# A change to a kernel

A Trainium2 kernel in Tile. Each change is traced through the code before it is run; then its result is given, and at the end why.

## The inputs

The reference program's inputs, by name, type and shape:

~~~text
x: float32 [8, 192, 64, 64]
L0_conv_w1: float32 [24, 192]
L0_conv_b1: float32 [24]
L0_conv_a1: float32 [1]
L0_conv_w2: float32 [24, 192]
L0_conv_b2: float32 [24]
L0_conv_a2: float32 [1]
L0_conv_wa: float32 [192, 192]
L0_conv_ba: float32 [192]
L0_conv_aa: float32 [1]
L1_conv_m0: float32 [192, 3, 1]
L1_conv_m1: float32 [192, 3, 3]
L1_conv_m2: float32 [192, 3, 3]
L1_conv_m3: float32 [192, 1, 3]
L1_conv_b0: float32 [192, 3, 1]
L1_conv_b1: float32 [192, 3, 1]
L1_conv_b2: float32 [192, 3, 1]
L1_conv_b3: float32 [192, 1, 1]
L1_conv_f0: float32 [192, 3, 1]
L1_conv_f1: float32 [192, 3, 1]
L1_conv_f2: float32 [192, 3, 1]
~~~

## The kernel

This version passes the check below.

~~~python
from collections import deque
from contextlib import ExitStack
import concourse.bass as bass
import concourse.tile as tile
from concourse import mybir
from concourse.masks import make_identity
from concourse._compat import with_exitstack
F32 = mybir.dt.float32
AF = mybir.ActivationFunctionType
ALU = mybir.AluOpType
AX = mybir.AxisListType
PSUM = bass.MemoryType.PSUM
@with_exitstack
def kernel_body(
    ctx: ExitStack,
    tc: tile.TileContext,
    x: bass.AP,
    w1t: bass.AP,
    b1: bass.AP,
    a1: bass.AP,
    w2t: bass.AP,
    b2: bass.AP,
    a2: bass.AP,
    wat: bass.AP,
    ba: bass.AP,
    aa: bass.AP,
    m0: bass.AP,
    m1: bass.AP,
    m2: bass.AP,
    m3: bass.AP,
    c0: bass.AP,
    c1: bass.AP,
    c2: bass.AP,
    c3: bass.AP,
    f0: bass.AP,
    f1: bass.AP,
    f2: bass.AP,
    out: bass.AP,
):
    nc = tc.nc
    B, C, H, W = x.shape
    N = H * W
    CR = w1t.shape[1]
    F = 512
    NB = N // F
    NC = NB // 2
    R = C // 3
    STEPS = 16
    IMG = NB * STEPS
    LEAD = STEPS + 6
    last = B * IMG
    xv = x.rearrange("b (r g) y z -> b r g (y z)", g=3)
    ov = out.rearrange("b (r g) y z -> b r g (y z)", g=3)
    const = ctx.enter_context(tc.tile_pool(name="const", bufs=1))
    xpool = ctx.enter_context(tc.tile_pool(name="xpool", bufs=3))
    xin = ctx.enter_context(tc.tile_pool(name="xin", bufs=2))
    vpool = ctx.enter_context(tc.tile_pool(name="vpool", bufs=NC + 2))
    fold = ctx.enter_context(tc.tile_pool(name="fold", bufs=1))
    kpool = ctx.enter_context(tc.tile_pool(name="kpool", bufs=2))
    work = ctx.enter_context(tc.tile_pool(name="work", bufs=1))
    small = ctx.enter_context(tc.tile_pool(name="small", bufs=2))
    dens = ctx.enter_context(tc.tile_pool(name="dens", bufs=1))
    ps_sc = ctx.enter_context(tc.tile_pool(name="ps_sc", bufs=1, space=PSUM))
    ps_mx = ctx.enter_context(tc.tile_pool(name="ps_mx", bufs=1, space=PSUM))
    ps_b = ctx.enter_context(tc.tile_pool(name="ps_b", bufs=1, space=PSUM))
    turns = []
    for i in range(2):
        turn = ps_b.tile([128, 2, F], F32, tag=f"b{i}", name=f"b{i}")
        turns.append(turn)
    ctx.enter_context(tc.manual_schedule())
    def load(t, b, c):
        for s in range(2):
            at = s * N // 2 + c * F
            nc.sync.dma_start(out=t[R * s : R * s + R], in_=xv[b, :, :, at : at + F])
    xi = {}
    free = {"xi": 2, "xc": 3}
    def visit(b, c, what):
        free["xi"] -= 1
        t = xin.tile([128, 3, F], F32, tag="xi", name=f"xi_{what}_{b}_{c}")
        load(t, b, c)
        xi[what, b, c] = t
    def leave(b, c, what):
        free["xi"] += 1
        xi.pop((what, b, c))
    visit(0, 0, "st")
    visit(0, 1, "st")
    ident = const.tile([128, 128], F32, name="ident")
    make_identity(nc, ident)
    gavg = const.tile([128, 128], F32, name="gavg")
    gq = gavg.rearrange("p (s a b) -> p s a b", s=2, b=2)
    idq = ident.rearrange("p (s a b) -> p s a b", s=2, b=2)
    gs = const.tile([128, R // 2], F32, name="gs")
    nc.vector.tensor_tensor(gs, idq[:, 0, :, 0], idq[:, 0, :, 1], ALU.add)
    nc.vector.tensor_tensor(gs, gs, idq[:, 1, :, 0], ALU.add)
    nc.vector.tensor_tensor(gs, gs, idq[:, 1, :, 1], ALU.add)
    nc.vector.tensor_scalar(gs, gs, 0.25, None, ALU.mult)
    for s in range(2):
        for i in range(2):
            nc.vector.tensor_copy(gq[:, s, :, i], gs)
    slope = const.tile([128, 3], F32, name="slope")
    for i, a in enumerate((a1, a2, aa)):
        nc.scalar.dma_start(out=slope[:, i : i + 1], in_=a.partition_broadcast(128))
    nslope = const.tile([128, 3], F32, name="nslope")
    nc.vector.tensor_scalar(nslope, slope, -1.0, None, ALU.mult)
    w1r = const.tile([128, 3, 128], F32, name="w1r")
    w2r = const.tile([128, 3, 128], F32, name="w2r")
    wa_sb = const.tile([128, 3, C], F32, name="wa_sb")
    bq = const.tile([128, 2], F32, name="bq")
    bk = const.tile([128, 2], F32, name="bk")
    ba_row = const.tile([128, C], F32, name="ba_row")
    one_row = const.tile([128, 128], F32, name="one_row")
    for t in (w1r, w2r, bq, ba_row, one_row):
        nc.vector.memset(t, 0.0)
    nc.vector.memset(one_row[0:1], 1.0)
    nc.vector.memset(one_row[R : R + 1], 1.0)
    nc.vector.tensor_reduce(out=bk[:, 0:1], in_=ident[:, CR::32], axis=AX.X, op=ALU.add)
    for k in range(4):
        nc.scalar.dma_start(out=bq[32 * k : 32 * k + CR, 0:1], in_=b1.unsqueeze(1))
        nc.scalar.dma_start(out=bk[32 * k : 32 * k + CR, 0:1], in_=b2.unsqueeze(1))
    for t in (bq, bk):
        nc.vector.tensor_scalar(t[:, 1:2], t[:, 0:1], -1.0, None, ALU.mult)
    bufs = []
    for i in range(17):
        buf = dens.tile([128, 2 * F], F32, tag=f"d{i}", name=f"d{i}")
        bufs.append(buf)
    st = bufs[0]
    s1 = st[:, 0 : 3 * CR].rearrange("p (g o) -> p g o", g=3)
    s2 = st[:, 3 * CR : 6 * CR].rearrange("p (g o) -> p g o", g=3)
    sa = st[:, 6 * CR : 6 * CR + 3 * C].rearrange("p (g o) -> p g o", g=3)
    sb = st[:, 6 * CR + 3 * C : 6 * CR + 4 * C]
    for s in range(2):
        p = slice(R * s, R * s + R)
        nc.scalar.dma_start(out=s1[p], in_=w1t.rearrange("(r g) o -> r g o", g=3))
        nc.scalar.dma_start(out=s2[p], in_=w2t.rearrange("(r g) o -> r g o", g=3))
        nc.scalar.dma_start(out=sa[p], in_=wat.rearrange("(r g) o -> r g o", g=3))
        nc.scalar.dma_start(out=sb[R * s : R * s + 1], in_=ba.unsqueeze(0))
    for k in range(4):
        at = slice(32 * k, 32 * k + CR)
        nc.vector.tensor_copy(w1r[:, :, at], s1)
        p = slice(R * (k % 2), R * (k % 2) + R)
        nc.vector.tensor_copy(w2r[p, :, at], s2[p])
    for g in range(3):
        nc.vector.tensor_copy(
            wa_sb[:, g, :].rearrange("p (h r) -> p h r", h=3),
            sa[:, g, :].rearrange("p (r h) -> p h r", h=3),
        )
    for s in range(2):
        p = slice(R * s, R * s + 1)
        nc.vector.tensor_copy(
            ba_row[p].rearrange("p (h r) -> p h r", h=3),
            sb[p].rearrange("p (r h) -> p h r", h=3),
        )
    negmax = const.tile([128, 4, 128], F32, name="negmax")
    nc.gpsimd.memset(negmax, 0.0)
    mm = const.tile([128, 3, 24], F32, name="mm")
    cb = const.tile([128, 3, 10], F32, name="cb")
    ff = const.tile([128, 3, 9], F32, name="ff")
    for src, dst, at, n in (
        (m0, mm, 0, 3), (m1, mm, 3, 9), (m2, mm, 12, 9), (m3, mm, 21, 3),
        (c0, cb, 0, 3), (c1, cb, 3, 3), (c2, cb, 6, 3), (c3, cb, 9, 1),
        (f0, ff, 0, 3), (f1, ff, 3, 3), (f2, ff, 6, 3),
    ):
        for s in range(2):
            nc.scalar.dma_start(
                out=dst[R * s : R * s + R, :, at : at + n],
                in_=src.rearrange("(r g) i j -> r g (i j)", g=3),
            )
    wsp = const.tile([128, 3, 24], F32, name="wsp")
    tf = const.tile([128, 3, 9], F32, name="tf")
    la = const.tile([128, 3, 3], F32, name="la")
    lb = const.tile([128, 3, 3], F32, name="lb")
    lc = const.tile([128, 3, 9], F32, name="lc")
    sp = bufs[1][:, 0:432].rearrange("p (a g n) -> p a g n", a=6, g=3)
    e = sp[:, 0]
    nc.vector.scalar_tensor_tensor(e, mm, -1.0, mm, ALU.mult, ALU.max)
    nc.scalar.activation(e, e, AF.Exp, scale=-1.0)
    d = sp[:, 1]
    nc.vector.tensor_scalar(d, e, 2.0, None, ALU.add)
    nc.vector.reciprocal(d, d)
    s = sp[:, 2]
    nc.vector.tensor_tensor(s, e, d, ALU.mult)
    z = sp[:, 3]
    nc.vector.tensor_tensor(z, s, s, ALU.mult)
    p = sp[:, 4]
    nc.vector.tensor_scalar(p, z, 1.0 / 15.0, None, ALU.mult)
    for k in (13.0, 11.0, 9.0, 7.0, 5.0, 3.0):
        nc.vector.scalar_tensor_tensor(p, p, 1.0 / k, z, ALU.add, ALU.mult)
    nc.vector.scalar_tensor_tensor(p, p, 1.0, s, ALU.add, ALU.mult)
    nc.vector.tensor_scalar(d, mm, 0.0, None, ALU.max)
    nc.vector.scalar_tensor_tensor(wsp, p, 2.0, d, ALU.mult, ALU.add)
    nc.scalar.activation(tf, ff, AF.Tanh)
    q = sp[:, 5, :, 0:3]
    nc.vector.tensor_copy(lb, cb[:, :, 3:6])
    for j in range(3):
        w1j = wsp[:, :, 3 + j : 12 : 3]
        nc.vector.tensor_tensor(
            lc[:, :, j::3], w1j, tf[:, :, j : j + 1].to_broadcast([128, 3, 3]), ALU.mult
        )
        nc.vector.tensor_tensor(
            q, w1j, cb[:, :, j : j + 1].to_broadcast([128, 3, 3]), ALU.mult
        )
        nc.vector.tensor_tensor(lb, lb, q, ALU.add)
        dst = q if j else la
        nc.vector.tensor_tensor(
            dst, w1j, wsp[:, :, j : j + 1].to_broadcast([128, 3, 3]), ALU.mult
        )
        if j:
            nc.vector.tensor_tensor(la, la, q, ALU.add)
    wx = const.tile([128, 3, 2, 3], F32, name="wx")
    bx = const.tile([128, 2, 3, 2, 3], F32, name="bx")
    nc.vector.tensor_copy(wx[:, :, 0, :], wsp[:, :, 0:3])
    nc.vector.tensor_copy(wx[:, :, 1, :], la)
    for i, k in enumerate((-0.5, 0.5)):
        nc.vector.scalar_tensor_tensor(
            bx[:, i, :, 0, :], wsp[:, :, 0:3], k, cb[:, :, 0:3], ALU.mult, ALU.add
        )
        nc.vector.scalar_tensor_tensor(bx[:, i, :, 1, :], la, k, lb, ALU.mult, ALU.add)
    due = {}
    now = [0]
    def at(t, fn, cost=0.0, act=0.0):
        due.setdefault(max(t, now[0]), []).append((fn, cost, act))
    credit = {"DVE": 0.0, "ACT": 0.0}
    units = deque()
    jobs = deque()
    guest = [0]
    stream = [False]
    loads = deque()
    def job(parts, first=False):
        hold = max(k for k, _, _, _, reads in parts if reads)
        (jobs.appendleft if first else jobs.append)((hold, parts))
    def misc():
        return turns[(now[0] // STEPS + 1) % 2]
    def request(kind, fn):
        loads.append((kind, fn))
    def run_due(t):
        todo = due.get(t, [])
        i = 0
        while i < len(todo):
            fn, cost, act = todo[i]
            fn()
            credit["DVE"] -= cost
            credit["ACT"] -= act
            i += 1
        due.pop(t, None)
    def work_off(t, rate):
        now[0] = t
        run_due(t)
        while jobs and guest[0] <= t:
            hold, parts = jobs[0]
            p = t % STEPS
            if stream[0] and (p < 3 or p + hold > STEPS - 2):
                break
            jobs.popleft()
            guest[0] = t + hold
            for k, fn, cost, act, _ in parts:
                at(t + k, fn, cost, act)
            run_due(t)
        held = set()
        for kind, fn in list(loads):
            if free[kind] > 0 and kind not in held:
                loads.remove((kind, fn))
                fn()
            else:
                held.add(kind)
        density_step(t, rate)
    stats = {}
    norms = {}
    def norm_stat(key, k, src):
        if key not in stats:
            stats[key] = small.tile(
                [128, 24, 6], F32, tag="st", bufs=3, name=f"st_{key[0]}_{key[1]}"
            )
        nc.vector.bn_stats(stats[key][:, k, :], src)
    def norm_end(key, n, t, then=None):
        nm = f"{key[0]}_{key[1]}"
        cell = {}
        def first():
            mv = cell["mv"] = small.tile([128, 2], F32, tag="mv", name=f"mv_{nm}")
            nc.vector.bn_aggr(mv, stats.pop(key)[:, 0:n, :])
        def mean():
            pm = cell["pm"] = misc()
            nc.tensor.matmul(pm[:, 0, 0:2], lhsT=gavg, rhs=cell["mv"], start=True, stop=True)
        def second():
            mv, pm = cell["mv"], cell["pm"]
            res = cell["res"] = small.tile([128, 2], F32, tag="nrm", bufs=4, name=f"nrm_{nm}")
            nc.vector.tensor_copy(res, pm[:, 0, 0:2])
            dv = cell["dv"] = small.tile([128, 2], F32, tag="dv", name=f"dv_{nm}")
            nc.vector.tensor_tensor(dv[:, 0:1], mv[:, 0:1], res[:, 0:1], ALU.subtract)
            nc.vector.tensor_tensor(dv[:, 0:1], dv[:, 0:1], dv[:, 0:1], ALU.mult)
            nc.vector.tensor_copy(dv[:, 1:2], dv[:, 0:1])
        def variance():
            pm = cell["pm"]
            nc.tensor.matmul(pm[:, 1, 0:2], lhsT=gavg, rhs=cell["dv"], start=True, stop=True)
        def third():
            res, pm = cell["res"], cell["pm"]
            ve = cell["ve"] = small.tile([128, 1], F32, tag="ve", name=f"ve_{nm}")
            nc.vector.tensor_tensor(ve, res[:, 1:2], pm[:, 1, 0:1], ALU.add)
            nc.vector.tensor_scalar(ve, ve, 1e-5, None, ALU.add)
            at(now[0] + 1, root, 0.0, 2.8)
            at(now[0] + 2, fourth, 1.5)
        def root():
            sq = cell["sq"] = small.tile([128, 1], F32, tag="sq", name=f"sq_{nm}")
            nc.scalar.activation(sq, cell["ve"], AF.Sqrt)
        def fourth():
            res, ve, sq = cell["res"], cell["ve"], cell["sq"]
            rq = small.tile([128, 1], F32, tag="rq", name=f"rq_{nm}")
            nc.vector.reciprocal(rq, sq)
            nc.vector.tensor_tensor(rq, rq, ve, ALU.mult)
            nc.vector.tensor_tensor(rq, rq, sq, ALU.add)
            nc.vector.tensor_scalar(rq, rq, 0.5, None, ALU.mult)
            nc.vector.reciprocal(res[:, 1:2], rq)
            norms[key] = res
            if key[1] == 1:
                nmr = small.tile([128, 1], F32, tag="nmr", name=f"nmr_{nm}")
                nc.vector.scalar_tensor_tensor(
                    nmr, res[:, 0:1], -1.0, res[:, 1:2], ALU.mult, ALU.mult
                )
                wn = small.tile([128, 3, 2, 3], F32, tag="wn", name=f"wn_{nm}")
                nc.vector.tensor_scalar(wn, wx, res[:, 1:2], None, ALU.mult)
                bn = small.tile([128, 2, 3, 2, 3], F32, tag="bn", name=f"bn_{nm}")
                for i in range(2):
                    nc.vector.scalar_tensor_tensor(
                        bn[:, i].rearrange("p a b c -> p (a b c)"),
                        wx.rearrange("p a b c -> p (a b c)"), nmr,
                        bx[:, i].rearrange("p a b c -> p (a b c)"), ALU.mult, ALU.add,
                    )
                norms[key] = wn, bn
            if then:
                then()
        def begin():
            job([
                (0, mean, 0.0, 0.0, True), (1, second, 0.8, 0.0, True),
                (2, variance, 0.0, 0.0, True), (3, third, 0.4, 0.0, True),
            ])
        at(t, first, 0.4)
        at(t + 1, begin)
    wf = {}
    def weights(b, then):
        res = norms[b, 0]
        cell = {}
        def scale():
            for k, src, n in (("q", w1r, 2), ("k", w2r, 1), ("v", wa_sb, 1)):
                d = wf[k, b] = fold.tile(
                    [128, 3, src.shape[2]], F32, tag=f"w{k}", bufs=n, name=f"w{k}_{b}"
                )
                nc.scalar.activation(d, src, AF.Copy, scale=res[:, 1:2])
            mb = cell["mb"] = fold.tile([128, 128], F32, tag="mb", name=f"mb_{b}")
            nc.vector.tensor_copy(mb, res[:, 0:1].to_broadcast([128, 128]))
        def products():
            pf = cell["pf"] = misc()
            p = slice(0, R)
            for g in range(3):
                nc.tensor.matmul(
                    pf[:, 0, 0:2], lhsT=wf["q", b][p, g, :], rhs=res[p, 0:2],
                    start=g == 0, stop=g == 2,
                )
            for g in range(3):
                nc.tensor.matmul(
                    pf[:, 0, 2:4], lhsT=wf["k", b][:, g, :], rhs=res[:, 0:2],
                    start=g == 0, stop=g == 2,
                )
            for g in range(3):
                nc.tensor.matmul(
                    pf[:, 1, 0:C], lhsT=cell["mb"][p], rhs=wf["v", b][p, g, :],
                    start=g == 0, stop=g == 2,
                )
        def offsets():
            pf = cell["pf"]
            for k, src, at_, n in (("bq", bq, 0, 2), ("bk", bk, 2, 1)):
                d = wf[k, b] = fold.tile([128, 2], F32, tag=k, bufs=n, name=f"{k}_{b}")
                nc.vector.tensor_tensor(
                    d[:, 0:1], src[:, 0:1], pf[:, 0, at_ : at_ + 1], ALU.subtract
                )
                nc.vector.tensor_scalar(d[:, 1:2], d[:, 0:1], -1.0, None, ALU.mult)
            d = wf["ba", b] = fold.tile([128, C], F32, tag="ba", name=f"ba_{b}")
            nc.vector.tensor_tensor(d, ba_row, pf[:, 1, 0:C], ALU.subtract)
            then()
        at(now[0] + 1, scale, 0.3, 2.0)
        at(now[0] + 3, lambda: job([
            (0, products, 0.0, 0.0, True), (1, offsets, 1.0, 0.0, True),
        ]))
    kt = {}
    vt = {}
    qt = {}
    def prelu(dst, src, nm, bias, nslope):
        n = 1
        for k in src.shape[1:]:
            n *= k
        parts = []
        def first():
            for i in range(2):
                u = work.tile([128, 768], F32, tag=f"pr{i}", name=f"pr{i}_{nm}")
                parts.append(u)
            for u, sign, k in zip(parts, (1.0, -1.0), (0, 1)):
                u = u[bias[1], 0:n] if bias else u[:, 0:n]
                if len(src.shape) == 3:
                    u = u.rearrange("p (a n) -> p a n", a=src.shape[1])
                if bias:
                    nc.scalar.activation(
                        u, src, AF.Relu, bias=bias[0][bias[1], k : k + 1], scale=sign
                    )
                else:
                    nc.scalar.activation(u, src, AF.Relu, scale=sign)
        def last():
            for i, d in enumerate(dst):
                m = n // len(dst)
                a, c_ = (
                    u[bias[1] if bias else slice(0, 128), m * i : m * i + m] for u in parts
                )
                if len(d.shape) == 3:
                    a, c_ = (u.rearrange("p (a n) -> p a n", a=d.shape[1]) for u in (a, c_))
                nc.vector.scalar_tensor_tensor(d, c_, nslope, a, ALU.mult, ALU.add)
        return first, last
    def keys(b, c, what, done=None):
        t = xi[what, b, c]
        cell = {}
        def begin():
            if b not in kt:
                kt[b] = kpool.tile([128, N // 4], F32, tag="k", name=f"k_{b}")
            pk = misc()
            for g in range(3):
                nc.tensor.matmul(
                    pk[:, 0, :], lhsT=wf["k", b][:, g, :], rhs=t[:, g, :], start=g == 0, stop=g == 2
                )
            p = slice(64 * (c % 2), 64 * (c % 2) + 64)
            u = (c // 2) * F
            cell["first"], cell["last"] = prelu(
                [kt[b][p, u : u + F]], pk[p, 0, :], f"k_{b}_{c}", (wf["bk", b], p), nslope[p, 1:2]
            )
            if done:
                done()
        job([
            (0, begin, 0.0, 0.0, True), (1, lambda: cell["first"](), 0.0, 1.4, True),
            (2, lambda: cell["last"](), 0.75, 0.0, False),
        ])
    def queries(b, c, what, done=None):
        t = xi[what, b, c]
        every = slice(0, 128)
        cell = {}
        def begin():
            q = qt[b, c] = work.tile([128, 2, F], F32, tag="q", bufs=2, name=f"q_{b}_{c}")
            pq = cell["pq"] = misc()
            for g in range(3):
                for s in range(2):
                    p = slice(R * s, R * s + R)
                    nc.tensor.matmul(
                        pq[:, s, :], lhsT=wf["q", b][p, g, :], rhs=t[p, g, :],
                        start=g == 0, stop=g == 2,
                    )
            for s in range(2):
                half(s)
            if done:
                done()
        def half(s):
            cell[s] = prelu(
                [qt[b, c][:, s, :]], cell["pq"][:, s, :], f"q_{b}_{c}_{s}", (wf["bq", b], every),
                nslope[:, 0:1],
            )
        job([
            (0, begin, 0.0, 0.0, True),
            (1, lambda: cell[0][0](), 0.0, 1.4, True), (2, lambda: cell[0][1](), 0.75, 0.0, False),
            (2, lambda: cell[1][0](), 0.0, 1.4, True), (3, lambda: cell[1][1](), 0.75, 0.0, False),
        ])
    def values(b, c, i, what, done=None):
        t = xi[what, b, c]
        cell = {}
        def begin():
            if (b, c) not in vt:
                v = vt[b, c] = vpool.tile([128, 2, 4, C + 1], F32, tag="v", name=f"v_{b}_{c}")
                nc.gpsimd.memset(v[:, :, :, C : C + 1], 1.0)
            v = vt[b, c]
            pv = misc()
            for j in range(2):
                k = 2 * i + j
                for g in range(4):
                    for s in range(2):
                        p = slice(R * s, R * s + R)
                        nc.tensor.matmul(
                            pv[:, s, j * C : j * C + C],
                            lhsT=t[p, g, k * 128 : k * 128 + 128] if g < 3 else one_row[p],
                            rhs=wf["v", b][p, g, :] if g < 3 else wf["ba", b][p],
                            start=g == 0, stop=g == 3,
                        )
            cell["first"], cell["last"] = prelu(
                [v[:, s, 2 * i : 2 * i + 2, 0:C] for s in range(2)],
                pv[:, :, 0 : 2 * C], f"v_{b}_{c}_{i}", None, nslope[:, 2:3],
            )
            if done:
                done()
        job([
            (0, begin, 0.0, 0.0, True), (1, lambda: cell["first"](), 0.0, 1.62, True),
            (2, lambda: cell["last"](), 1.2, 0.0, False),
        ])
    rowmax = {}
    def tile_of(q, n, j):
        a = (n % 2) * 256 + (j % 2) * 128
        return q[:, j // 2, a : a + 128]
    def max_step(m):
        b, n, i = m // IMG, m % IMG // STEPS, m % STEPS
        if b >= B:
            return
        if i == 0:
            rowmax[b, n] = small.tile([128, 4, 4], F32, tag="rm", bufs=3, name=f"rm_{b}_{n}")
        j, k = divmod(i, 4)
        sc = ps_mx.tile([128, 2, F], F32, tag="mx", name=f"mx_{b}_{n}_{i}")
        for s in range(2):
            g = 2 * (k % 2) + s
            r = slice(32 * g, 32 * g + CR)
            u = (k // 2) * F
            nc.tensor.matmul(
                sc[:, s, :], lhsT=tile_of(qt[b, n // 2], n, j)[r], rhs=kt[b][r, u : u + F],
                start=True, stop=True,
            )
        nc.vector.tensor_reduce(
            out=rowmax[b, n][:, j, k : k + 1], in_=sc, axis=AX.XY, op=ALU.max
        )
        if i == STEPS - 1:
            max_end(b, n)
    def max_end(b, n):
        rm = small.tile([128, 4], F32, tag="rn", name=f"rn_{b}_{n}")
        nm = negmax
        cell = {}
        def collect():
            nc.vector.tensor_reduce(
                out=rm, in_=rowmax.pop((b, n)), axis=AX.X, op=ALU.max, negate=True
            )
            nc.vector.tensor_copy(nm[:, :, CR::32], rm.unsqueeze(2).to_broadcast([128, 4, 4]))
        def turn():
            pt = cell["pt"] = misc()
            for t in range(4):
                nc.tensor.transpose(pt[:, 0, t * 128 : (t + 1) * 128], nm[:, t, :], ident)
        def add():
            u = (n % 2) * 256
            q = qt[b, n // 2][:, :, u : u + 256]
            nc.vector.tensor_tensor(
                q, q, cell["pt"][:, 0, :].rearrange("p (s t) -> p s t", s=2), ALU.add
            )
        def begin():
            job([(0, turn, 0.0, 0.0, True), (1, add, 0.7, 0.0, True)], first=True)
        at(now[0], collect, 0.4)
        at(now[0] + 1, begin)
    ex = {}
    acc = {}
    xc = {}
    loaded = {}
    def scores(t):
        b, n, p = t // IMG, t % IMG // STEPS, t % STEPS
        sc = ps_sc.tile([128, 2, F], F32, tag="sc", name=f"sc_{b}_{n}_{p}")
        e = ex[t] = work.tile([128, 2, F], F32, tag="e", bufs=2, name=f"e_{b}_{n}_{p}")
        u = (n % 2) * 256
        for s in range(2):
            g = 2 * (p % 2) + s
            r = slice(32 * g, 32 * g + CR + 1)
            k = (p // 2) * 128
            nc.tensor.matmul(
                sc[:, s, :], lhsT=kt[b][r, k : k + 128], rhs=qt[b, n // 2][r, :, u : u + 256],
                start=True, stop=True,
            )
        return lambda: nc.scalar.activation(e, sc, AF.Exp)
    def attend(t):
        b, n, p = t // IMG, t % IMG // STEPS, t % STEPS
        if p == 0:
            acc[b, n] = turns[(b * NB + n) % 2].rearrange("p a (j c) -> p (a j) c", j=2)
        a, e = acc[b, n], ex.pop(t)
        v = vt[b, 2 * (p // 8) + p % 2]
        for s in range(2):
            for j in range(4):
                nc.tensor.matmul(
                    a[:, j, 0 : C + 1], lhsT=e[:, s, j * 128 : j * 128 + 128],
                    rhs=v[:, s, p // 2 % 4, :],
                    start=p == 0 and s == 0 and j % 2 == 0, stop=p == STEPS - 1 and s == 1,
                    skip_group_check=True,
                )
        if p == STEPS - 1:
            finish(b, n, t)
    def finish(b, n, t):
        a = acc.pop((b, n))
        rc = small.tile([128, 4], F32, tag="rc", name=f"rc_{b}_{n}")
        o = work.tile([128, 2, 3, 2, R], F32, tag="o", name=f"o_{b}_{n}")
        cell = {}
        def invert():
            nc.vector.reciprocal(rc, a[:, :, C])
        def evacuate():
            for j in range(4):
                dst = o[:, j % 2, :, j // 2, :]
                src = a[:, j, 0:C].rearrange("p (g r) -> p g r", g=3)
                if j % 2:
                    nc.vector.tensor_scalar(dst, src, rc[:, j : j + 1], None, ALU.mult)
                else:
                    nc.scalar.activation(dst, src, AF.Copy, scale=rc[:, j : j + 1])
        def turn():
            po = cell["po"] = misc().rearrange("p a (j c) -> p (a j) c", j=2)
            for k in range(2):
                for g in range(3):
                    nc.tensor.transpose(
                        po[:, g, k * 128 : k * 128 + 128],
                        o[:, k, g].rearrange("p s r -> p (s r)"), ident,
                    )
        u = slice((n % 4) * 256, (n % 4) * 256 + 256)
        def residual():
            xcc = xc[b, n // 4]
            nc.vector.tensor_tensor(xcc[:, :, u], xcc[:, :, u], cell["po"][:, 0:3, :], ALU.add)
            at(now[0] + 1, stat, 1.3)
        def stat():
            for g in range(3):
                norm_stat((b, 1), 3 * n + g, xc[b, n // 4][:, g, u])
            if n == NB - 1:
                norm_end((b, 1), 3 * NB, now[0] + 1, lambda: density(b))
        def begin():
            if now[0] >= loaded.get((b, n // 4), 2 * last):
                job([(0, turn, 0.0, 0.0, True), (1, residual, 1.0, 0.0, True)], first=True)
            else:
                at(now[0] + 1, begin)
        at(t + 1, invert, 0.2)
        at(t + 2, evacuate, 0.85, 0.85)
        at(t + 4, begin)
    ACT_RATE = 3.2
    COST = {"DVE": 1.22, "ACT": 1.23, "TANH": 1.05}
    zs = {}
    class Unit:
        def __init__(self, b, c, g, s):
            self.key = b, c, g, s
            self.at = {}
            self.buf = {}
            self.todo = {"DVE": deque(), "ACT": deque()}
            self.left = {"l": 6, "t": 9, "z": 1}
            self.held = {"l": 0, "t": 0, "z": 0}
            add = self.add
            for i in range(3):
                add("ACT", ("t", 0, i), [], self.tanh0, makes="t")
                add("ACT", ("l", 1, i), [], self.linear, makes="l")
            for i in range(3):
                for j in range(3):
                    add(
                        "DVE", ("mix", i, j), [("t", 0, j), ("l", 1, i)], self.mix,
                        frees=("t", 0, j) if i == 2 else None,
                    )
                add("ACT", ("t", 1, i), [("mix", i, 2)], self.tanh, makes="t")
            for i in range(3):
                add("DVE", ("gate", 1, i), [("t", 1, i)], self.gate, frees=("t", 1, i))
            for i in range(3):
                add("ACT", ("l", 2, i), [("gate", 1, 0)], self.scaled, makes="l")
                for j in (1, 2):
                    add("DVE", ("add", 2, i, j), [("gate", 1, j), ("l", 2, i)], self.more)
                add("ACT", ("t", 2, i), [("add", 2, i, 2)], self.tanh, makes="t")
            for i in range(3):
                add("DVE", ("gate", 2, i), [("t", 2, i)], self.gate, frees=("t", 2, i))
            add("ACT", ("l", 3, 0), [("gate", 2, 0)], self.scaled, makes="z")
            for j in (1, 2):
                add("DVE", ("add", 3, 0, j), [("gate", 2, j), ("l", 3, 0)], self.more)
        def add(self, eng, name, after, fn, makes=None, frees=None):
            self.todo[eng].append((name, after, fn, makes, frees))
        def name(self, k):
            return "_".join(str(i) for i in (*k, *self.key))
        def take(self, k, kind):
            self.left[kind] -= 1
            self.held[kind] += 1
            self.buf[k] = bufs.pop(0)
            if kind == "z":
                zs[self.key] = self.buf[k]
        def give(self, k):
            self.held[k[0]] -= 1
            bufs.append(self.buf[k])
        def src(self):
            b, c, g, s = self.key
            return xc[b, c][:, g, :]
        def tanh0(self, k):
            b, c, g, s = self.key
            wn, bn = norms[b, 1]
            i = k[2]
            nc.scalar.activation(
                self.buf[k], self.src(), AF.Tanh, bias=bn[:, s, g, 0, i : i + 1],
                scale=wn[:, g, 0, i : i + 1],
            )
        def linear(self, k):
            b, c, g, s = self.key
            wn, bn = norms[b, 1]
            i = k[2]
            nc.scalar.activation(
                self.buf[k], self.src(), AF.Identity, bias=bn[:, s, g, 1, i : i + 1],
                scale=wn[:, g, 1, i : i + 1],
            )
        def tanh(self, k):
            nc.scalar.activation(self.buf[k], self.buf["l", k[1], k[2]], AF.Tanh)
        def scaled(self, k):
            g = self.key[2]
            n, i = k[1], k[2]
            w = 3 + 9 * (n - 1) + 3 * i
            nc.scalar.activation(
                self.buf[k], self.buf["l", n - 1, 0], AF.Identity,
                bias=cb[:, g, 3 * n + i : 3 * n + i + 1], scale=wsp[:, g, w : w + 1],
            )
        def stt(self, dst, src, factor):
            nc.vector.scalar_tensor_tensor(dst, src, factor, dst, ALU.mult, ALU.add)
        def mix(self, k):
            g, i, j = self.key[2], k[1], k[2]
            self.stt(self.buf["l", 1, i], self.buf["t", 0, j], lc[:, g, 3 * i + j : 3 * i + j + 1])
        def gate(self, k):
            g, n, i = self.key[2], k[1], k[2]
            f = 3 * n + i
            self.stt(self.buf["l", n, i], self.buf["t", n, i], tf[:, g, f : f + 1])
        def more(self, k):
            g, n, i, j = self.key[2], *k[1:]
            w = 3 + 9 * (n - 1) + 3 * i + j
            self.stt(self.buf["l", n, i], self.buf["l", n - 1, j], wsp[:, g, w : w + 1])
            if (n, i, j) == (2, 2, 2):
                for q in range(3):
                    self.give(("l", 1, q))
            if (n, j) == (3, 2):
                for q in range(3):
                    self.give(("l", 2, q))
                b, c, g, s = self.key
                if s == 1:
                    ending(b, c, g)
        def need(self):
            most = dict(self.left, t=max(0, min(self.left["t"], 1 - self.held["t"])))
            return sum(most.values())
        def step(self, eng, t, older):
            todo = self.todo[eng]
            while todo and credit[eng] > 0:
                name, after, fn, makes, frees = todo[0]
                if any(self.at.get(a, t) >= t for a in after if eng == "ACT" or a[0] in "lt"):
                    return
                if makes and len(bufs) <= sum(u.need() for u in older) + len(endings):
                    return
                todo.popleft()
                if makes:
                    self.take(name, makes)
                fn(name)
                self.at[name] = t
                if frees:
                    self.give(frees)
                credit[eng] -= COST["TANH" if name[0] == "t" and name[1] else eng]
    def density_step(t, rate):
        credit["DVE"] = min(credit["DVE"] + rate, 2 * rate)
        act = ACT_RATE if t < last else rate
        credit["ACT"] = min(credit["ACT"] + act, act)
        for eng in ("ACT", "DVE"):
            for n in range(min(3, len(units))):
                units[n].step(eng, t, list(units)[:n])
        while units and not units[0].todo["DVE"]:
            units.popleft()
    def density(b):
        for c in range(2):
            for g in range(3):
                for s in range(2):
                    units.append(Unit(b, c, g, s))
    endings = []
    def ending(b, c, g):
        z = [zs.pop((b, c, g, i)) for i in range(2)]
        cell = {}
        def total():
            if not bufs:
                at(now[0] + 1, total)
                return
            endings.pop()
            t = now[0]
            s = cell["s"] = bufs.pop(0)
            nc.gpsimd.tensor_tensor(s, z[0], z[1], ALU.add)
            at(t + 2, signs, 0.0, 1.1)
            at(t + 4, sigmoids, 0.0, 4.7)
            at(t + 6, size, 0.0, 1.1)
            at(t + 7, store, 1.3)
        def signs():
            s = cell["s"]
            nc.scalar.activation(s, s, AF.Sign, scale=-1.0)
            for i in range(2):
                nc.gpsimd.tensor_tensor(z[i], z[i], s, ALU.mult)
            bufs.append(s)
        def sigmoids():
            for i in range(2):
                nc.scalar.activation(z[i], z[i], AF.Sigmoid)
            nc.gpsimd.tensor_tensor(z[0], z[1], z[0], ALU.subtract)
            bufs.append(z[1])
        def size():
            nc.scalar.activation(z[0], z[0], AF.Abs)
        def store():
            x_ = xc[b, c][:, g, :]
            nc.vector.scalar_tensor_tensor(x_, z[0], 1e-6, x_, ALU.max, ALU.add)
            bufs.append(z[0])
            for i in range(2):
                k = i * N // 2 + c * 2 * F
                nc.sync.dma_start(
                    out=ov[b, :, g, k : k + 2 * F], in_=x_[R * i : R * i + R]
                )
            if g == 2:
                xc.pop((b, c))
                free["xc"] += 1
        endings.append(0)
        at(now[0] + 1, total)
    def look(b, c, t, then):
        def begin():
            visit(b, c, "st")
            for g in range(3):
                at(now[0] + 3 + 2 * g, lambda g=g: stat(g), 0.7)
        def stat(g):
            norm_stat((b, 0), 3 * c + g, xi["st", b, c][:, g, :])
            if g == 2:
                leave(b, c, "st")
                then()
        at(t, lambda: request("xi", begin))
    def use(b, c, what, t, k, q, v):
        left = [k + q + 2 * v]
        def done():
            left[0] -= 1
            if not left[0]:
                leave(b, c, what)
        def begin():
            visit(b, c, what)
            at(now[0] + 4, work)
        def work():
            if k:
                keys(b, c, what, done)
            if q:
                queries(b, c, what, done)
            if v:
                for i in range(2):
                    values(b, c, i, what, done)
        at(t, lambda: request("xi", begin))
    def prepare(b, t):
        seen = []
        def then():
            seen.append(0)
            if len(seen) == NC:
                norm_end((b, 0), 3 * NC, now[0] + 1, lambda: weights(b, normed))
        def normed():
            for c in range(NC):
                use(b, c, "kv", max(now[0], t + 56 + 12 * c), 1, 0, c < 2)
            use(b, 0, "q", t + 97, 0, 1, 0)
        for c in range(NC):
            look(b, c, t + 4 + 12 * c, then)
        for c in (2, 3):
            use(b, c, "v", t + 112 + 6 * (c - 2), 0, 0, 1)
    def within(b, t):
        for c in range(1, NC):
            use(b, c, "q", t + 32 * (c - 1), 0, 1, 0)
        for c in range(2):
            def fetch(c=c):
                free["xc"] -= 1
                t = xpool.tile([128, 3, 2, F], F32, tag="xc", name=f"xc_{b}_{c}")
                for i in range(2):
                    load(t[:, :, i, :], b, 2 * c + i)
                xc[b, c] = t.rearrange("p g a n -> p g (a n)")
                loaded[b, c] = now[0] + 4
            at(t + 64 * c + 6, lambda fetch=fetch: request("xc", fetch))
    for c in range(NC):
        if c >= 2:
            visit(0, c, "st")
        for g in range(3):
            norm_stat((0, 0), 3 * c + g, xi["st", 0, c][:, g, :])
        leave(0, c, "st")
    def settle():
        while jobs or any(k <= now[0] + 8 for k in due):
            work_off(now[0], 0.0)
            now[0] += 1
    norm_end((0, 0), 3 * NC, 0, lambda: weights(0, lambda: None))
    settle()
    for c in range(NC):
        use(0, c, "kv", now[0], 1, c == 0, 1)
        settle()
    for m in range(LEAD):
        max_step(m)
        settle()
    assert not due and not loads
    now[0] = 0
    guest[0] = 0
    stream[0] = True
    RATE = 4.5
    scores(0)()
    for t in range(last):
        b = t // IMG
        if t % IMG == 0:
            within(b, t)
            if b + 1 < B:
                prepare(b + 1, t)
        now[0] = t
        run = scores(t + 1) if t + 1 < last else None
        max_step(t + LEAD)
        if run:
            run()
        attend(t)
        work_off(t, RATE - 1.215)
    t = last
    while due or units or jobs or loads:
        work_off(t, RATE)
        t += 1
def kernel(**inputs):
    import numpy as _np
    import concourse.bacc as _bacc
    import concourse.tile as _tile
    from concourse import mybir as _mybir
    from concourse.bass_utils import run_bass_kernel_spmd as _run
    given = [
        ("x", inputs["x"]),
        ("w1t", inputs["L0_conv_w1"].T),
        ("b1", inputs["L0_conv_b1"]),
        ("a1", inputs["L0_conv_a1"]),
        ("w2t", inputs["L0_conv_w2"].T),
        ("b2", inputs["L0_conv_b2"]),
        ("a2", inputs["L0_conv_a2"]),
        ("wat", inputs["L0_conv_wa"].T),
        ("ba", inputs["L0_conv_ba"]),
        ("aa", inputs["L0_conv_aa"]),
    ]
    for name in ("m0", "m1", "m2", "m3", "b0", "b1", "b2", "b3", "f0", "f1", "f2"):
        given.append((f"den_{name}", inputs[f"L1_conv_{name}"]))
    nc = _bacc.Bacc("TRN2", target_bir_lowering=False, num_devices=1)
    arrays, args = {}, []
    for name, a in given:
        a = _np.ascontiguousarray(a)
        arrays[f"in_{name}_dram"] = a
        args.append(nc.dram_tensor(f"in_{name}_dram", a.shape, _mybir.dt.from_np(a.dtype), kind="ExternalInput").ap())
    shape, dtype = (inputs["x"].shape, "float32")
    dt = _mybir.dt.from_np(_np.dtype(dtype))
    args.append(nc.dram_tensor("out_0_dram", shape, dt, kind="ExternalOutput").ap())
    with _tile.TileContext(nc) as tc:
        kernel_body(tc, *args)
    r = _run(nc, [arrays], core_ids=[0])
    return r.results[0]["out_0_dram"]
~~~

## The check

Each version is built for the chip and then run in the instruction-level simulator with its race detector on. The run must end, and the outputs must be finite and agree with the reference within bounds. A version can fail by a data race, a semaphore race, a deadlock, NaN or inf, wrong values, a read of memory that it has not written, or a refusal by the build. The simulator fills memory that was never written with NaN and refuses most reads of bytes that still belong to an earlier tile. Tile gives a tile its slot at its first write; tiles of one tag take their slots in the order in which the code first writes them, while other ready work may be reordered; a deadlock over slots is found when the kernel is built.

## Change 1, to the kernel above

~~~diff
--- before.py
+++ after.py
@@ -54,7 +54,7 @@
     const = ctx.enter_context(tc.tile_pool(name="const", bufs=1))
     xpool = ctx.enter_context(tc.tile_pool(name="xpool", bufs=3))
     xin = ctx.enter_context(tc.tile_pool(name="xin", bufs=2))
-    vpool = ctx.enter_context(tc.tile_pool(name="vpool", bufs=NC + 2))
+    vpool = ctx.enter_context(tc.tile_pool(name="vpool", bufs=1))
     fold = ctx.enter_context(tc.tile_pool(name="fold", bufs=1))
     kpool = ctx.enter_context(tc.tile_pool(name="kpool", bufs=2))
     work = ctx.enter_context(tc.tile_pool(name="work", bufs=1))
@@ -217,8 +217,8 @@
         nc.vector.scalar_tensor_tensor(bx[:, i, :, 1, :], la, k, lb, ALU.mult, ALU.add)
     due = {}
     now = [0]
-    def at(t, fn, cost=0.0, act=0.0):
-        due.setdefault(max(t, now[0]), []).append((fn, cost, act))
+    def at(t, fn, cost=0.0, act=0.0, pe=0.0):
+        due.setdefault(max(t, now[0]), []).append((fn, cost, act, pe))
     credit = {"DVE": 0.0, "ACT": 0.0}
     units = deque()
     jobs = deque()
@@ -226,7 +226,7 @@
     stream = [False]
     loads = deque()
     def job(parts, first=False):
-        hold = max(k for k, _, _, _, reads in parts if reads)
+        hold = max(p[0] + p[5] for p in parts)
         (jobs.appendleft if first else jobs.append)((hold, parts))
     def misc():
         return turns[(now[0] // STEPS + 1) % 2]
@@ -236,24 +236,28 @@
         todo = due.get(t, [])
         i = 0
         while i < len(todo):
-            fn, cost, act = todo[i]
+            fn, cost, act, pe = todo[i]
             fn()
-            credit["DVE"] -= cost
-            credit["ACT"] -= act
+            credit["DVE"] += pe - cost
+            credit["ACT"] += pe - act
             i += 1
         due.pop(t, None)
     def work_off(t, rate):
         now[0] = t
         run_due(t)
         while jobs and guest[0] <= t:
-            hold, parts = jobs[0]
             p = t % STEPS
-            if stream[0] and (p < 3 or p + hold > STEPS - 2):
+            fits = [
+                k for k, (hold, _) in enumerate(jobs)
+                if not stream[0] or (p >= 4 and p + hold < STEPS)
+            ]
+            if not fits:
                 break
-            jobs.popleft()
+            hold, parts = jobs[fits[0]]
+            del jobs[fits[0]]
             guest[0] = t + hold
-            for k, fn, cost, act, _ in parts:
-                at(t + k, fn, cost, act)
+            for k, fn, cost, act, pe, _ in parts:
+                at(t + k, fn, cost, act, pe)
             run_due(t)
         held = set()
         for kind, fn in list(loads):
@@ -329,8 +333,8 @@
                 then()
         def begin():
             job([
-                (0, mean, 0.0, 0.0, True), (1, second, 0.8, 0.0, True),
-                (2, variance, 0.0, 0.0, True), (3, third, 0.4, 0.0, True),
+                (0, mean, 0.0, 0.0, 0.4, 0), (1, second, 0.8, 0.0, 0.0, 0),
+                (2, variance, 0.0, 0.0, 0.4, 0), (3, third, 0.4, 0.0, 0.0, 1),
             ])
         at(t, first, 0.4)
         at(t + 1, begin)
@@ -377,10 +381,15 @@
             then()
         at(now[0] + 1, scale, 0.3, 2.0)
         at(now[0] + 3, lambda: job([
-            (0, products, 0.0, 0.0, True), (1, offsets, 1.0, 0.0, True),
+            (0, products, 0.0, 0.0, 2.0, 0), (1, offsets, 1.0, 0.0, 0.0, 1),
         ]))
     kt = {}
     vt = {}
+    vtiles = []
+    for i in range(NC + 2):
+        v = vpool.tile([128, 2, 4, C + 1], F32, tag=f"v{i}", name=f"v{i}")
+        nc.gpsimd.memset(v[:, :, :, C : C + 1], 1.0)
+        vtiles.append(v)
     qt = {}
     def prelu(dst, src, nm, bias, nslope):
         n = 1
@@ -430,8 +439,8 @@
             if done:
                 done()
         job([
-            (0, begin, 0.0, 0.0, True), (1, lambda: cell["first"](), 0.0, 1.4, True),
-            (2, lambda: cell["last"](), 0.75, 0.0, False),
+            (0, begin, 0.0, 0.0, 2.6, 0), (1, lambda: cell["first"](), 0.0, 1.4, 0.0, 0),
+            (2, lambda: cell["last"](), 0.75, 0.0, 0.0, -1),
         ])
     def queries(b, c, what, done=None):
         t = xi[what, b, c]
@@ -457,18 +466,16 @@
                 nslope[:, 0:1],
             )
         job([
-            (0, begin, 0.0, 0.0, True),
-            (1, lambda: cell[0][0](), 0.0, 1.4, True), (2, lambda: cell[0][1](), 0.75, 0.0, False),
-            (2, lambda: cell[1][0](), 0.0, 1.4, True), (3, lambda: cell[1][1](), 0.75, 0.0, False),
-        ])
+            (0, begin, 0.0, 0.0, 2.6, 0), (1, lambda: cell[0][0](), 0.0, 1.4, 0.0, 0),
+            (2, lambda: cell[0][1](), 0.75, 0.0, 0.0, 0),
+            (2, lambda: cell[1][0](), 0.0, 1.4, 0.0, 0),
+            (3, lambda: cell[1][1](), 0.75, 0.0, 0.0, -1),
+        ], first=True)
     def values(b, c, i, what, done=None):
         t = xi[what, b, c]
         cell = {}
         def begin():
-            if (b, c) not in vt:
-                v = vt[b, c] = vpool.tile([128, 2, 4, C + 1], F32, tag="v", name=f"v_{b}_{c}")
-                nc.gpsimd.memset(v[:, :, :, C : C + 1], 1.0)
-            v = vt[b, c]
+            v = vt[b, c] = vtiles[(NC * b + c) % len(vtiles)]
             pv = misc()
             for j in range(2):
                 k = 2 * i + j
@@ -488,8 +495,8 @@
             if done:
                 done()
         job([
-            (0, begin, 0.0, 0.0, True), (1, lambda: cell["first"](), 0.0, 1.62, True),
-            (2, lambda: cell["last"](), 1.2, 0.0, False),
+            (0, begin, 0.0, 0.0, 2.8, 0), (1, lambda: cell["first"](), 0.0, 1.62, 0.0, 0),
+            (2, lambda: cell["last"](), 1.2, 0.0, 0.0, -1),
         ])
     rowmax = {}
     def tile_of(q, n, j):
@@ -536,7 +543,7 @@
                 q, q, cell["pt"][:, 0, :].rearrange("p (s t) -> p s t", s=2), ALU.add
             )
         def begin():
-            job([(0, turn, 0.0, 0.0, True), (1, add, 0.7, 0.0, True)], first=True)
+            job([(0, turn, 0.0, 0.0, 0.8, 0), (1, add, 0.7, 0.0, 0.0, 1)], first=True)
         at(now[0], collect, 0.4)
         at(now[0] + 1, begin)
     ex = {}
@@ -576,25 +583,25 @@
     def finish(b, n, t):
         a = acc.pop((b, n))
         rc = small.tile([128, 4], F32, tag="rc", name=f"rc_{b}_{n}")
-        o = work.tile([128, 2, 3, 2, R], F32, tag="o", name=f"o_{b}_{n}")
+        o = [
+            work.tile([128, 3, 2, R], F32, tag=f"o{k}", name=f"o{k}_{b}_{n}") for k in range(2)
+        ]
         cell = {}
         def invert():
             nc.vector.reciprocal(rc, a[:, :, C])
-        def evacuate():
-            for j in range(4):
-                dst = o[:, j % 2, :, j // 2, :]
-                src = a[:, j, 0:C].rearrange("p (g r) -> p g r", g=3)
-                if j % 2:
-                    nc.vector.tensor_scalar(dst, src, rc[:, j : j + 1], None, ALU.mult)
-                else:
-                    nc.scalar.activation(dst, src, AF.Copy, scale=rc[:, j : j + 1])
+        def evacuate(k):
+            for j in (k, k + 2):
+                nc.scalar.activation(
+                    o[k][:, :, j // 2, :], a[:, j, 0:C].rearrange("p (g r) -> p g r", g=3),
+                    AF.Copy, scale=rc[:, j : j + 1],
+                )
         def turn():
             po = cell["po"] = misc().rearrange("p a (j c) -> p (a j) c", j=2)
             for k in range(2):
                 for g in range(3):
                     nc.tensor.transpose(
                         po[:, g, k * 128 : k * 128 + 128],
-                        o[:, k, g].rearrange("p s r -> p (s r)"), ident,
+                        o[k][:, g].rearrange("p s r -> p (s r)"), ident,
                     )
         u = slice((n % 4) * 256, (n % 4) * 256 + 256)
         def residual():
@@ -608,13 +615,14 @@
                 norm_end((b, 1), 3 * NB, now[0] + 1, lambda: density(b))
         def begin():
             if now[0] >= loaded.get((b, n // 4), 2 * last):
-                job([(0, turn, 0.0, 0.0, True), (1, residual, 1.0, 0.0, True)], first=True)
+                job([(0, turn, 0.0, 0.0, 1.3, 0), (1, residual, 1.0, 0.0, 0.0, 1)], first=True)
             else:
                 at(now[0] + 1, begin)
         at(t + 1, invert, 0.2)
-        at(t + 2, evacuate, 0.85, 0.85)
-        at(t + 4, begin)
-    ACT_RATE = 3.2
+        for k in range(2):
+            at(t + 2 + k, lambda k=k: evacuate(k), 0.0, 0.85)
+        at(t + 5, begin)
+    ACT_RATE = 2.9
     COST = {"DVE": 1.22, "ACT": 1.23, "TANH": 1.05}
     zs = {}
     class Unit:
@@ -865,7 +873,7 @@
     now[0] = 0
     guest[0] = 0
     stream[0] = True
-    RATE = 4.5
+    RATE = 4.1
     scores(0)()
     for t in range(last):
         b = t // IMG
~~~

### Trace

1. Hunks in order.
 - `vpool` goes from `bufs=NC + 2` to `bufs=1`.
 - `at` and `run_due` gain a `pe` credit.
 - `hold` becomes `max(p[0] + p[5])`. The job window becomes `p >= 4 and p + hold < STEPS`, with the first fitting job taken.
 - Job tuples get `pe` and an offset; `queries` now uses `first=True`.
 - Six fixed tiles `v0..v5` are memset once and indexed `(NC * b + c) % 6`.
 - `o` is split into tags `o0`, `o1` (one buffer each), written by ACT only at t+2 and t+3; `begin` moves from t+4 to t+5.
 - `ACT_RATE` goes 3.2 to 2.9, `RATE` 4.5 to 4.1.

2. Sizes. `attend` reads `vt[b, 2 * (p // 8) + p % 2]`, so c is 0..3, NC=4, NB=8, and IMG=128 steps. `idq` gives R=64, C=192. The v tiles stay six in number, and o0 plus o1 hold the 768 floats of the old o. SBUF does not grow.

3. Do the fixed v tiles get overwritten early? Image 1, c=2 takes index 6%6=0, the tile of image 0, c=0. Its load comes at 112 and `work` at 116. The finish turn takes 116, so values begin at 118 and 119, and `last` writes at 120 and 121. Image 0 reads that tile last at p=6, t=118. c=3 takes index 1, last read at 119, and is written after 124. Image 2 has 8%6=2,3, then 4,5, which are idle by then. Column C is memset once, and the `last` writes cover only `0:C`. Tile orders the write after the read. Closed.

4. Do the PSUM turns overlap? The accumulator of block n-1 is evacuated at p=1 and p=2, and jobs start at p>=4. `values` and `keys` have hold 1: begin at p=14 reads PSUM at p=15, before the next `attend` at p=0. `queries` has hold 2 and its second PSUM read at +2, p<=15. `run_due(t)` runs before the next job begins, so each read is issued before the next guest's matmul. The split `pr0`/`pr1` also keeps `last` ahead of the following `first`. Closed.

5. Are the q rows ready? For image b+1, c=0: load at 97, `work` at 101, turn at 100..102, queries at 102, last half at 105. `max_step` for m=128 comes at t=106. For keys c=3: `work` at 96, begin 104, last 106, and its first read is k=3 at t=109. Closed.

6. When does the second norm finish? Take image 0's end, with times relative to t=128. Finish of n=7 registers `begin` at 4. `use(b,1,"q",t)` also reaches `work` at 4, registered later, so its `appendleft` puts queries ahead: 4..6. Turn is at 6, residual 7, stat 8, bn_aggr 9, and the mean job is queued at 10. The max job comes at 10 through `first=True` and holds until 12. Mean has hold 3+1=4, and 12+4<16 is false. It waits for the next block: turn at 20, mean at 22, third at 25, root 26, fourth 27. So `density(0)` starts at 27. In the passing code the turn was queued at 3 and mean ran at 7, so density began near 12.

7. Who waits on density? `xpool` has three buffers. Image 0 holds two, image 1 c=0 takes the third at 6, and image 1 c=1 is requested at 70. It needs `free["xc"]`, given back only when `store` of (0,0,g=2) runs, which requires the sixth Unit to be done. `total` is one step after the ending and `store` seven after that: +8. Then `loaded = now + 4`.

8. How late may that be? Finish of image 1, n=4 evacuates at 81 and 82 into o0 and o1. Its `begin` polls from 84 until `now >= loaded`. n=5 evacuates at 97 and 98 into new tiles of the same single-buffer tags. The turn of n=4 has hold 2 and must start by p=13, which is 93. So `loaded` <= 93, the store <= 89, and the sixth Unit must end by 81.

9. Can six Units end by 81? DVE entries per Unit: mix 9, gate 3, add 6, gate 3, add 2 = 23; six make 138, or 168.4 credit at 1.22. From 27 to 81 the rate is 4.1-1.215=2.885, giving about 156 to 159 over 54 to 55 steps, plus at most one rate carried. Other work in that span:
 - three turns, residuals, stats and inverts: net -3.6;
 - three maxima: -0.9;
 - two queries: +2.2;
 - mean chain: about -1 to -2;
 - products: +0.7;
 - first keys and values: about +3.5;
 - six look stats: -4.2.
 The sum is about -4, with the two stores at 1.3 each left out. That leaves near 158 to 160, about 130 entries, fewer than 138 even if no credit went to younger Units. `step` is offered for three Units, so the seventh and eighth also take some whenever an older one stalls on a dependency. The sixth Unit ends after 81, more likely near 88 to 94.

10. Does the old count agree with passing? Start 12, rate 3.285 less about 0.3: 168/3=56, so near 69 to 75, store by 83, loaded by 87; the turn of n=4 is issued well before 97. The margin existed and is consumed by the 15 later steps and the lower rate.

11. What follows? The turn of n=4 is issued after 97. At 97 and 98, ACT's evacuation first writes `o0_1_5` and `o1_1_5`, whose slots are released only after PE's transposes of `o0_1_4` and `o1_1_4`. ACT is strict FIFO per the Trainium skill's TensorE page, so the Exp activations of later steps stand behind that evacuation. PE matmuls complete in program order by the same page, and `attend` of those steps, which needs the Exps, precedes the late transposes. Under `manual_schedule` the written order is kept. Evacuation waits on transpose, transpose on attend, attend on Exp, Exp on evacuation: a cycle.

12. Remaining places. The ACT-only evacuation reads PSUM and writes SBUF with a [128,1] scale, which is legal. `rc` has two buffers and is read by step +3. `prepare` and `within` matter only with B>=2, and the cycle needs only image 1.

13. Weighing. The v rotation and PSUM windows hold. The schedule of density against `xc` and the single `o0`/`o1` slots misses its deadline by several steps on this count. The credit sums are approximate, yet the shortfall exceeds their error. The forecast is a slot deadlock, found at the build.

Verdict before the run: it deadlocks (chance of passing: 22 in 100).

### Result

The version deadlocked.

~~~text
DeadlockException: Deadlock detected!
Tile o0_1_5_5819 (needed by I-5866, InstActivation from kernel.py::594) is waiting for a slot of tag 'o0' of pool 'work' (bufs=1); all of that tag's slots are held by o0_1_4_5353.
Tile sc_1_6_4_5905 (needed by I-5907, InstMatmult from kernel.py::562) is waiting for a slot of tag 'sc' of pool 'ps_sc' (bufs=1); all of that tag's slots are held by sc_1_6_3_5874.
Tile xi_v_2_2_6256 (needed by I-6257, InstDMACopy from kernel.py::74) is waiting for a slot of tag 'xi' of pool 'xin' (bufs=2); all of that tag's slots are held by xi_kv_2_3_5748, xi_q_2_0_5868.
If the tiles on a line above must be live at the same time, raise bufs= for their tag or give some of them another tag.
  line 924, in kernel: with _tile.TileContext(nc) as tc:
~~~

## Trying a fix

Step 11 found it: `o0_1_5` needs the slot that `o0_1_4` holds, and `sc_1_6_4` stalls behind. Steps 6 and 9 give the two sources: queries overtaking block 7's turn, and `RATE` 4.1. Only about 100 floats of SBUF remain, so another `o` buffer cannot fit.

~~~diff
--- before.py
+++ after.py
@@ -471,5 +471,5 @@
             (2, lambda: cell[1][0](), 0.0, 1.4, 0.0, 0),
             (3, lambda: cell[1][1](), 0.75, 0.0, 0.0, -1),
-        ], first=True)
+        ], first=c != 1)
     def values(b, c, i, what, done=None):
         t = xi[what, b, c]
@@ -874,5 +874,5 @@
     guest[0] = 0
     stream[0] = True
-    RATE = 4.1
+    RATE = 4.5
     scores(0)()
     for t in range(last):
~~~

Block 7's turn runs at 4, queries at 6, mean at 8 and density starts at 13, not 27. With 4.5 and the `pe` credits, about 177 DVE entries fit by 81; 138 plus some younger work are needed. The queries finish at 9, just before `max_step` reads them at 10. Tile six-deep V rotation is untouched. The lower `ACT_RATE` and buffer stalls are the remaining risk, probably smaller than the margin. Chance of passing: 84 in 100.

The patched version passed the check.

The check now passes, so earlier density meets block 4's deadline; the patched version was not run on a chip. The patch cures the lateness. It gives up the lower `RATE` and first place for the `c == 1` queries; neither hunk was run alone. "Only about 100 floats of SBUF remain" is a count against about 208 KiB that no run tested. `o0` and `o1` stay single, so a later `store` could bring the deadlock back.

## Why change 1 failed

A tile that reuses a slot is first written only after the last use of the tile before it, by the check's slot rule; the lateness is read from the code. With the written order kept by `manual_schedule`, ACT's strict FIFO and PE's program order, from the Trainium skill's TensorE page as step 11 says, make that wait a cycle. Before the change `mean` held 3 steps, block 7's turn ran at 3 and `RATE` was 4.5, so density began near 12.

On a chip. The build stops while the instructions are being ordered, so no program exists and nothing reaches a chip.

The trace in hindsight. Steps 6 to 11 decided it, with the true cause.

Step 9, "-1 to -2" for the mean chain: 0.4 + 0.8 + 0.4 + 1.5 - 0.8 gives -2.3. Step 9 counts three inverts, but four fall in the span, at 32, 48, 64 and 80, for 0.2 more. Step 9, "near 158 to 160": 156 to 159, less about 4.8 and 2.6 for the two stores, plus at most one rate of 2.9, is near 151 to 154, so the shortfall is larger. Step 10, "less about 0.3": without `pe` credit the costs are near 34 over 62 steps, about 0.55; the sixth `Unit` still ends near 75, before 81. Step 4 credits the split `pr0`/`pr1` with keeping `last` ahead of the following `first`; the order in which `at` registers them in `due` does that. Step 12, "matter only with B>=2": `within` is called for every image and gives image 0 its later queries and its `xc`; only `prepare` needs a second image.

The result shows at least three images, by `xi_v_2_2`; the printed shape of x has 8. It also settles that the turn of block 4 was not issued before the evacuation at 97. The exact end of the sixth `Unit` stays an estimate, in the patched version too.

To carry over. When job windows, queue order or work rates change in a hand-ordered schedule whose tags reuse their slots, recount the longest chain up to the step that must free each slot before its next tile's first write. A job that just misses its window waits for the window of the next block.
